# A change to a kernel

A Trainium2 kernel in raw Bass. Each change is traced through the code before it is run; then its result is given, and at the end why.

## The inputs

The reference program's inputs, by name, type and shape:

~~~text
x: float32 [8, 256, 256]
ctx_768: float32 [8, 77, 192]
L0_xattn_Wq: float32 [256, 256]
L0_xattn_bq: float32 [256]
L0_xattn_Wk: float32 [192, 256]
L0_xattn_bk: float32 [256]
L0_xattn_Wv: float32 [192, 256]
L0_xattn_bv: float32 [256]
L0_xattn_Wo: float32 [256, 256]
L0_xattn_bo: float32 [256]
L0_ffn_router_w: float32 [256, 8]
L0_ffn_router_b: float32 [8]
L0_ffn_expert_w: float32 [8, 256, 256]
L0_ffn_expert_b: float32 [8, 256]
~~~

## The kernel

This version passes the check below. Parts that the changes do not touch are left out, as marked.

~~~python
from contextlib import ExitStack
import numpy as np
import concourse.bass as bass
from concourse import mybir
ALU = mybir.AluOpType
ACT = mybir.ActivationFunctionType
F32 = mybir.dt.float32
BF16 = mybir.dt.bfloat16
I32 = mybir.dt.int32
U32 = mybir.dt.uint32
AX_X = mybir.AxisListType.X
P = 128
TWO_BF16_ONES = float(np.array([0x3F803F80], np.uint32).view(np.float32)[0])
def xattn_moe_kernel(nc, x, ctx_in, wq, bq, wk, bk, wv, bv, wo, bo, router_w, router_b, expert_w, expert_b, out):
    B, SQ, DM = x.shape
    _, SK, DC = ctx_in.shape
    NE = router_w.shape[1]
    HEADS = 16
    DH = DM // HEADS
    C = DM // P
    HC = P // DH
    T = SQ // P
    NT = B * T
    CC = 2
    DCC = DC // CC
    U = HEADS // 2
    HB = B // 2
    EPS = 1e-5
    QBLK, KBLK = (0, 0, 0, 1, 1, 2), (0, 1, 2, 0, 1, 0)
    NBLK = len(QBLK)
    QRING = 4
    SCALE = DH ** -0.5
    RB = B - 2
    RT = RB * T
    ST = RT + NE - 1
    XRING, YRING = 6, 4
    assert DM == 256 and SQ == 256 and T == 2 and C == 2 and B % 2 == 0
    x_v = x.rearrange("b (p i) d -> b p i d", i=T)
    out_v = out.rearrange("b (p i) d -> b p i d", i=T)
    q_dram = nc.dram_tensor("q_parts", (B, 3, DM, SQ), BF16, kind="Internal").ap()
    sorted_x = nc.dram_tensor("sorted_x", (ST * P, DM), F32, kind="Internal").ap()
    sorted_y = nc.dram_tensor("sorted_y", (ST * P, DM), F32, kind="Internal").ap()
    k_dram = nc.dram_tensor("k_parts", (3, DM, B * SK), BF16, kind="Internal").ap()
    with ExitStack() as ctx:
        def sb(name, shape, dt=F32):
            return ctx.enter_context(nc.sbuf_tensor(name, shape, dt))
        def sem(name):
            return ctx.enter_context(nc.semaphore(name))
        NBANK = 4
        bank = [ctx.enter_context(nc.psum_tensor(f"bank{i}", [P, 512], F32)) for i in range(NBANK)]
        s_ps = [ctx.enter_context(nc.psum_tensor(f"s_ps{i}", [P, 512], F32)) for i in range(2)]
        pv_ps = [ctx.enter_context(nc.psum_tensor(f"pv_ps{i}", [P, 512], F32)) for i in range(2)]
        ident = sb("ident", [P, P])
# ... lines 54 to 62 left out
        wk_sb = sb("wk_sb", [DCC, CC, DM])
        wv_sb = sb("wv_sb", [DCC, CC, DM])
        wo_sb = sb("wo_sb", [P, C, DM])
        wr_sb = sb("wr_sb", [P, C, NE])
        we_sb = sb("we_sb", [P, C, NE, DM])
        bq_sb = sb("bq_sb", [P, C])
        bq_s = sb("bq_s", [P, C])
        bk_sb = sb("bk_sb", [P, C])
        bv_sb = sb("bv_sb", [P, C])
        bv_bc = sb("bv_bc", [P, C, P])
        bo_sb = sb("bo_sb", [P, DM])
        br_sb = sb("br_sb", [P, NE])
        be_sb = sb("be_sb", [P, NE, DM])
        ctx_sb = sb("ctx_sb", [SK, B, DC])
        ctxT = sb("ctxT", [DCC, CC, B * SK])
        KROWS = NBLK * DH + 2
        kT = sb("kT", [P, C, B * SK])
        kr = sb("kr", [P, C, B * SK])
        kpart = sb("kpart", [P, 3, C, B * SK], BF16)
        kst = sb("kst", [KROWS, HEADS, B * SK], BF16)
        q32 = sb("q32", [P, C, SQ])
        qr = sb("qr", [P, C, SQ])
# ... lines 85 to 87 left out
        x_sb = sb("x_sb", [P, B, T, DM])
# ... lines 89 to 121 left out
        row_f = sb("row_f", [P, RT])
        row = sb("row", [P, RT], I32)
        past = sb("past", [1, ST, NE])
        exp_f = sb("exp_f", [1, ST])
        exp_of = sb("exp_of", [1, ST], I32)
        zeros = kr[:, 0, 0:DM]
        xs = [kpart[:].rearrange("p t c k -> p (t c k)").bitcast(F32)[:, n * DM:(n + 1) * DM] for n in range(XRING)]
        ys = [kT[:].rearrange("p c k -> p (c k)")[:, n * DM:(n + 1) * DM] for n in range(YRING)]
        xsT = [qr[:, n] for n in range(2)]
        names = ("zeroed ident sel vaug_z vaug_set kst_ones probs_z wq wk wv bcol ctx wo bo router we be bqs bvb "
                 "ctxT ctxT_sb kT kT_sb kh kr km kl kwr krd xT xT_sb q q_sb qh qr qm ql nmrow "
                 "v v_sb bn1 ag1 var1 rstd1 xn1 bvo bo2 xbias mx smax nmh nml nm nm_sb "
                 "scores exp pv pv_sb oT rec onorm aT aT_sb wo_ps x2 bn2 ag2 var2 rstd2 xn2 x2T x2T_sb "
                 "lg_ps lg oh all acc out "
                 "sort_c oh_z zeros zfill rank sortd st exp_of scattered xsT xsT_sb y y_sb comb").split()
        S = {n: sem("s_" + n) for n in names}
        s_qwr = [sem(f"s_qwr{i}") for i in range(2)]
        s_qrd = [sem(f"s_qrd{i}") for i in range(QRING)]
        s_xs = [sem(f"s_xs{i}") for i in range(XRING)]
        s_ys = [sem(f"s_ys{i}") for i in range(YRING)]
        s_back = [sem(f"s_back{b}") for b in range(RB)]
        s_biased = [sem(f"s_biased{i}") for i in range(NT - RT)]
        s_rt = [sem(f"s_rt{i}") for i in range(3)]
        s_gate = [sem(f"s_gate{i}") for i in range(3)]
        s_elg = [sem(f"s_elg{i}") for i in range(3)]
        def group(t0):
            return 0 if t0 == 0 else 1 + (t0 - RT) // T
        s_xload = [sem(f"s_xload{b}") for b in range(B)]
        FRONT, MAXI, BACK = 3, 1, -1
        STEPS = range(-FRONT, B)
        def valid(b):
            return 0 <= b < B
# ... lines 154 to 167 left out
        G = NE // 2
        E, L = B - 2, B - 1
        EARLY = 7
        TAIL = [("x2T", E, 0), ("oT", L, 0), ("oT", L, 1), ("lg", E, 0), ("all", 0, 0), ("aT", L, 0), ("all", 1, 0),
                ("wo", L, 0), *[("all", g, 0) for g in range(2, EARLY)], *[("tile", n, 0) for n in range(4)],
                ("x2T", L, 0), ("tile", 4, 0), ("tile", 5, 0), ("lg", L, 0), *[("tile", n, 0) for n in range(6, ST)],
                *[("all", g, 0) for g in range(EARLY, 2 * G * T)]]
        def biases_at(j):
            kind, n, _ = j
            if kind == "all" and n < G:
                return [(RT + 1, 2 * n), (RT + 1, 2 * n + 1)]
            if kind == "all" and n < 2 * G:
                return [(RT, 2 * (n - G)), (RT, 2 * (n - G) + 1)]
            if kind == "tile" and 6 <= n < 6 + NE:
                return [(RT + 2, n - 6)]
            if kind == "all" and 2 * G <= n < 3 * G:
                return [(RT + 3, 2 * (n - 2 * G)), (RT + 3, 2 * (n - 2 * G) + 1)]
            return []
        order = [j for step in STEPS for u in range(U) for j in jobs_at(step, u)]
        order += [j for j in TAIL if j[0] != "tile"]
        bank_of = {j: bank[n % NBANK] for n, j in enumerate(order)}
        before = {j: (order[n - NBANK] if n >= NBANK else None) for n, j in enumerate(order)}
        def freed_by(job):
            kind, b, k = job
            return {"mx": (S["smax"], 8 * b + k + 1), "nm": (S["nm_sb"], b + 1), "wo": (S["x2"], b + 1),
                    "x2T": (S["x2T_sb"], b + 1), "lg": (S["lg"], b + 1), "oT": (S["onorm"], T * b + k + 1),
                    "aT": (S["aT_sb"], b + 1), "xT": (S["xT_sb"], b + 1), "q": (S["q_sb"], C * (b + 1)),
                    "v": (S["v_sb"], b + 1), "rank": (S["sortd"], 5), "all": (S["acc"], 2 * (b + 1)),
                    "bvo": (S["bo2"], 1)}[kind]
        block = ctx.enter_context(nc.Block())
        @block.sync
        def _(sp):
            sp.dma_start(x_sb[:, 0], x_v[0]).then_inc(s_xload[0], 16)
            sp.dma_start(wq_sb[:], wq.rearrange("(c p) n -> p c n", p=P)).then_inc(S["wq"], 16)
            for b in range(1, 4):
                sp.dma_start(x_sb[:, b], x_v[b]).then_inc(s_xload[b], 16)
            sp.dma_start(wo_sb[:], wo.rearrange("(c p) n -> p c n", p=P)).then_inc(S["wo"], 16)
            sp.dma_start(bo_sb[:], bo.unsqueeze(0).broadcast_to([P, DM])).then_inc(S["bo"], 16)
            sp.wait_ge(S["kl"], 1)
            sp.dma_start(k_dram.rearrange("t (c p) k -> p t c k", p=P), kpart[:]).then_inc(S["kwr"], 16)
            sp.wait_ge(S["kwr"], 16)
            for i, part in enumerate(KBLK):
                sp.dma_start(kst[i * DH:(i + 1) * DH],
                             k_dram[part].rearrange("(h d) k -> d h k", d=DH)).then_inc(S["krd"], 16)
            for b in range(4, B):
                sp.dma_start(x_sb[:, b], x_v[b]).then_inc(s_xload[b], 16)
            for step in STEPS:
                m, f = step + MAXI, step + FRONT
                if valid(m):
                    sp.wait_ge(S["nm_sb"], m + 1)
                    if m >= QRING:
                        sp.wait_ge(S["scores"], U * (m - QRING + 1))
                    for a in range(2):
                        sp.dma_start(qst[NBLK * DH + a:NBLK * DH + a + 1, m % QRING],
                                     nmaxT[a * HEADS:(a + 1) * HEADS, :]).then_inc(S["nmrow"], 16)
                if valid(f):
                    sp.wait_ge(S["ql"], f + 1)
                    sp.dma_start(q_dram[f].rearrange("t (c p) s -> p t c s", p=P), qpart[:, f % 2]).then_inc(s_qwr[f % 2], 16)
                    if f >= QRING:
                        sp.wait_ge(S["scores"], U * (f - QRING + 1))
                    sp.wait_ge(s_qwr[f % 2], 16 * (f // 2 + 1))
                    for i, part in enumerate(QBLK):
                        sp.dma_start(qst[i * DH:(i + 1) * DH, f % QRING],
                                     q_dram[f, part].rearrange("(h d) s -> d h s", d=DH)).then_inc(s_qrd[f % QRING], 16)
                e = step + 1
                if 0 <= e < NE:
                    sp.dma_start(we_sb[:, :, e], expert_w[e].rearrange("(c p) n -> p c n", p=P)).then_inc(S["we"], 16)
                    sp.dma_start(be_sb[:, e], expert_b[e:e + 1].broadcast_to([P, DM])).then_inc(S["be"], 16)
                    t0, t1 = -(-ST * e // NE), -(-ST * (e + 1) // NE)
                    if e == 0:
                        sp.wait_ge(S["zeros"], 1)
                    sp.dma_start(sorted_x.rearrange("(t p) d -> p t d", p=P)[:, t0:t1],
                                 zeros.unsqueeze(1).broadcast_to([P, t1 - t0, DM])).then_inc(S["zfill"], 16)
            sp.wait_ge(S["scattered"], 16 * RT)
            for n in range(ST + XRING - 1):
# ... lines 243 to 251 left out
            sp.wait_ge(s_biased[0], NE)
            sp.dma_start(out_v[E], x_sb[:, E]).then_inc(S["out"], 16)
            for b in range(RB):
                sp.wait_ge(S["comb"], T * (b + 1))
                sp.dma_start(out_v[b], x_sb[:, b]).then_inc(S["out"], 16)
            for i in range(T):
                sp.wait_ge(S["acc"], NE * (T + i + 1))
                sp.dma_start(out_v[L][:, i], x_sb[:, L, i]).then_inc(S["out"], 16)
            sp.wait_ge(S["out"], 16 * (B - 1 + T))
        @block.gpsimd
        def _(pool):
            g = nc.gpsimd
            g.memset(ident[:], 0.0).then_inc(S["zeroed"], 1)
            g.memset(identb[:], 0.0).then_inc(S["zeroed"], 1)
            g.memset(minus_half[:], -0.5).then_inc(S["zeroed"], 1)
            pool.wait_ge(S["zeroed"], 3)
            for m in (ident, identb):
                g.affine_select(out=m[:], in_=m[:], compare_op=ALU.not_equal, fill=1.0, base=0,
                                pattern=[[-1, P]], channel_multiplier=1).then_inc(S["ident"], 1)
            g.iota(iota_e[:], pattern=[[1, NE]], base=0, channel_multiplier=0,
                   allow_small_or_imprecise_dtypes=True).then_inc(S["ident"], 1)
            g.memset(before_me[:], 1.0).then_inc(S["sort_c"], 1)
            g.memset(all_ones[:], 1.0).then_inc(S["sort_c"], 1)
            g.memset(upto[:], 1.0).then_inc(S["sort_c"], 1)
            g.memset(oh[:], 0.0).then_inc(S["oh_z"], 1)
            g.iota(iota_t[:], pattern=[[1, ST]], base=0, channel_multiplier=0,
                   allow_small_or_imprecise_dtypes=True).then_inc(S["sort_c"], 1)
            g.iota(iota_rows[:], pattern=[[P, RT]], base=0, channel_multiplier=0,
                   allow_small_or_imprecise_dtypes=True).then_inc(S["sort_c"], 1)
            pool.wait_ge(S["sort_c"], 5)
            g.affine_select(out=before_me[:], in_=before_me[:], compare_op=ALU.is_gt, fill=0.0, base=0,
                            pattern=[[1, P]], channel_multiplier=-1).then_inc(S["sort_c"], 1)
            g.affine_select(out=upto[:], in_=upto[:], compare_op=ALU.is_ge, fill=0.0, base=0,
                            pattern=[[1, NE], [-1, NE]], channel_multiplier=0).then_inc(S["sort_c"], 1)
            def norm1(b):
                pool.wait_ge(S["var1"], b + 1)
                g.tensor_tensor(rstd[:, b, :], mv[:, b, :, 1], minus_half[:], ALU.pow).then_inc(S["rstd1"], 1)
                pool.wait_ge(S["rstd1"], b + 1)
                if b >= 1:
                    pool.wait_ge(S["xT"], b)
                for i in range(T):
                    g.tensor_scalar(xn[:, i], x_sb[:, b, i], mv[:, b, i, 0:1], rstd[:, b, i:i + 1],
                                    ALU.add, ALU.mult).then_inc(S["xn1"], 1)
            def norm2(k):
                pool.wait_ge(S["var2"], k + 1)
                g.tensor_tensor(rstd2[:, k, :], mv2[:, k, :, 1], minus_half[:], ALU.pow).then_inc(S["rstd2"], 1)
                pool.wait_ge(S["rstd2"], k + 1)
                for i in range(T):
                    g.tensor_scalar(xn2[:, k, i], x_sb[:, k, i], mv2[:, k, i, 0:1], rstd2[:, k, i:i + 1],
                                    ALU.add, ALU.mult).then_inc(S["xn2"], 1)
            norm1(0)
            g.memset(vaug[:], 0.0).then_inc(S["vaug_z"], 1)
            pool.wait_ge(S["vaug_z"], 1)
            g.memset(vaug[:, :, :, DH:DH + 1], 1.0).then_inc(S["vaug_set"], 1)
            for step in STEPS:
                k, f = step + BACK, step + FRONT
                if step >= 0 and valid(step):
                    pool.wait_ge(S["bo2"], 1)
                    pool.wait_ge(S["xn1"], T * (step + 1))
                    g.tensor_tensor(x_sb[:, step], x_sb[:, step], bo_sb[:].unsqueeze(1).broadcast_to([P, T, DM]),
                                    ALU.add).then_inc(S["xbias"], 1)
                if valid(f + 1):
                    norm1(f + 1)
                if valid(f):
                    pool.wait_ge(S["qm"], f + 1)
                    g.tensor_tensor(qpart[:, f % 2, 2], qr[:], qpart[:, f % 2, 1], ALU.subtract).then_inc(S["ql"], 1)
                if valid(k):
                    norm2(k)
            pool.wait_ge(S["sortd"], 7)
            pool.wait_ge(S["zfill"], 16 * NE)
            pool.wait_ge(S["xn2"], RT)
            for t in range(RT):
                g.indirect_dma_start(sorted_x[:, :], bass.IndirectOffsetOnAxis(ap=row[:, t:t + 1].bitcast(U32), axis=0),
                                     xn2[:, t // T, t % T], None).then_inc(S["scattered"], 16)
            norm2(L)
            for n in range(YRING):
                pool.wait_ge(s_ys[n], 16 * len(range(n, ST, YRING)))
            pool.wait_ge(S["scattered"], 16 * RT)
            for t in range(RT):
                g.indirect_dma_start(xn2[:, t // T, t % T], None, sorted_y[:, :],
                                     bass.IndirectOffsetOnAxis(ap=row[:, t:t + 1].bitcast(U32), axis=0)).then_inc(s_back[t // T], 16)
        @block.scalar
        def _(act):
            a = nc.scalar
            act.dma_start(ctx_sb[:], ctx_in.rearrange("b s d -> s b d")).then_inc(S["ctx"], 16)
            act.dma_start(wk_sb[:], wk.rearrange("(c p) n -> p c n", p=DCC)).then_inc(S["wk"], 16)
            for bias, bias_sb in ((bk, bk_sb), (bq, bq_sb), (bv, bv_sb)):
                act.dma_start(bias_sb[:], bias.rearrange("(c p) -> p c", p=P),
                              allow_slow_non_contiguous=True).then_inc(S["bcol"], 16)
            act.dma_start(wv_sb[:], wv.rearrange("(c p) n -> p c n", p=DCC)).then_inc(S["wv"], 16)
            act.dma_start(wr_sb[:], router_w.rearrange("(c p) n -> p c n", p=P)).then_inc(S["router"], 16)
            act.dma_start(br_sb[:], router_b.unsqueeze(0).broadcast_to([P, NE])).then_inc(S["router"], 16)
            act.wait_ge(S["bcol"], 48)
            a.mul(bq_s[:], bq_sb[:], SCALE).then_inc(S["bqs"], 1)
            a.copy(bv_bc[:], bv_sb[:].unsqueeze(2).broadcast_to([P, C, P])).then_inc(S["bvb"], 1)
            for n in range(4):
                c, half = n // 2, n % 2
                act.wait_ge(S["ctxT"], n + 1)
                a.copy(ctxT[:, c, half * HB * SK:(half + 1) * HB * SK],
                       bank[n][0:DCC, 0:HB * SK]).then_inc(S["ctxT_sb"], 1)
            kbanks = [*s_ps, *pv_ps]
            for n in range(4):
                half, m = n // 2, n % 2
                act.wait_ge(S["kT"], n + 1)
                a.activation(kT[:, m, half * HB * SK:(half + 1) * HB * SK], kbanks[n][:, 0:HB * SK], ACT.Identity,
                             bias=bk_sb[:, m:m + 1]).then_inc(S["kT_sb"], 1)
            act.wait_ge(S["kT_sb"], 4)
            a.copy(kpart[:, 0], kT[:]).then_inc(S["kh"], 1)
            act.wait_ge(S["bqs"], 1)
            def take_xT(b):
                act.wait_ge(S["xT"], b + 1)
                if b >= 1:
                    act.wait_ge(S["q"], b)
                a.copy(xnT[:].rearrange("p c s -> p (c s)"), bank_of["xT", b, 0][:]).then_inc(S["xT_sb"], 1)
            def take_q(b):
                act.wait_ge(S["q"], b + 1)
                if b >= 1:
                    act.wait_ge(S["qr"], b)
                for m in range(C):
                    a.activation(q32[:, m], bank_of["q", b, 0][:, m * SQ:(m + 1) * SQ], ACT.Identity,
                                 bias=bq_s[:, m:m + 1], scale=SCALE).then_inc(S["q_sb"], 1)
                act.wait_ge(S["q_sb"], C * (b + 1))
                if b >= 2:
                    act.wait_ge(s_qwr[b % 2], 16 * (b // 2))
                a.copy(qpart[:, b % 2, 0], q32[:]).then_inc(S["qh"], 1)
            def take_v(b):
                act.wait_ge(S["v"], b + 1)
                if b == 0:
                    act.wait_ge(S["vaug_set"], 1)
                a.copy(vaug[0:SK, b, :, 0:DH],
                       bank_of["v", b, 0][0:SK, 0:DM].rearrange("p (h e) -> p h e", e=DH)).then_inc(S["v_sb"], 1)
            def take_nm(b):
                act.wait_ge(S["nm"], b + 1)
                if b >= 1:
                    act.wait_ge(S["nmrow"], 32 * b)
                a.copy(nmaxT[:], bank_of["nm", b, 0][0:2 * HEADS, 0:P].bitcast(BF16)).then_inc(S["nm_sb"], 1)
            def take_pv(b, half):
                act.wait_ge(S["pv"], 4 * b + 2 * half + 2)
                if b >= 1:
                    act.wait_ge(S["oT"], T * b)
                a.copy(rawT[:, 2 * half:2 * half + 2, :].rearrange("p q s -> p (q s)"), pv_ps[half][:]).then_inc(S["pv_sb"], 1)
            def take_aT(b):
                act.wait_ge(S["aT"], b + 1)
                if b >= 1:
                    act.wait_ge(S["wo_ps"], b)
                a.copy(attnT[:].rearrange("p c s -> p (c s)"), bank_of["aT", b, 0][:]).then_inc(S["aT_sb"], 1)
            def take_x2T(b):
                act.wait_ge(S["x2T"], b + 1)
                if b >= 2:
                    act.wait_ge(S["lg_ps"], b - 1)
                a.copy(xn2T[:, :, b % 2, :],
                       bank_of["x2T", b, 0][:].rearrange("p (c s) -> p c s", c=C)).then_inc(S["x2T_sb"], 1)
            def take_xsT(n):
                act.wait_ge(S["xsT"], n + 1)
                if n >= 2:
                    act.wait_ge(S["y"], n - 1)
                a.copy(xsT[n % 2], s_ps[n % 2][:, 0:DM]).then_inc(S["xsT_sb"], 1)
            def exp_logits(t0, t1):
                act.wait_ge(s_rt[group(t0)], 2)
                a.activation(elg[:, t0:t1], lgm[:, t0:t1], ACT.Exp).then_inc(s_elg[group(t0)], 1)
            for step in STEPS:
                m, f, k = step + MAXI, step + FRONT, step + BACK
                for u in range(U):
                    if valid(step):
                        n = U * step + u
                        act.wait_ge(S["scores"], n + 1)
                        if n == 0:
                            act.wait_ge(S["probs_z"], 1)
                        if n >= 4:
                            act.wait_ge(S["pv"], (n - 4) // 2 + 1)
                        a.activation(probs[0:SK, n % 4].rearrange("p r s -> p (r s)"), s_ps[n % 2][0:SK, :],
                                     ACT.Exp).then_inc(S["exp"], 1)
# ... lines 424 to 461 left out
        def _(dve):
            v = nc.vector
            def moments(b, stats_, mv_, n):
                for i in range(T):
                    v.bn_stats(stats_[:, b, i, :], x_sb[:, b, i, :]).then_inc(S["bn" + n], 1)
                for i in range(T):
                    dve.wait_ge(S["bn" + n], T * b + i + 1)
                    v.bn_aggr(mv_[:, b, i, :], stats_[:, b, i, :]).then_inc(S["ag" + n], 1)
                dve.wait_ge(S["ag" + n], T * (b + 1))
                v.tensor_scalar(mv_[:, b, :, 1], mv_[:, b, :, 1], EPS, None, ALU.add)
                v.tensor_scalar(mv_[:, b, :, 0], mv_[:, b, :, 0], -1.0, None, ALU.mult).then_inc(S["var" + n], 1)
            def first_moments(b):
                dve.wait_ge(s_xload[b], 16)
                moments(b, stats, mv, "1")
            def key_parts():
                dve.wait_ge(S["kh"], 1)
                v.tensor_tensor(kr[:], kT[:], kpart[:, 0], ALU.subtract).then_inc(S["kr"], 1)
                dve.wait_ge(S["kr"], 1)
                v.tensor_copy(kpart[:, 1], kr[:]).then_inc(S["km"], 1)
                dve.wait_ge(S["km"], 1)
                v.tensor_tensor(kpart[:, 2], kr[:], kpart[:, 1], ALU.subtract).then_inc(S["kl"], 1)
            def query_parts(b):
                dve.wait_ge(S["qh"], b + 1)
                if b >= 1:
                    dve.wait_ge(S["ql"], b)
                v.tensor_tensor(qr[:], q32[:], qpart[:, b % 2, 0], ALU.subtract).then_inc(S["qr"], 1)
                dve.wait_ge(S["qr"], b + 1)
                v.tensor_copy(qpart[:, b % 2, 1], qr[:]).then_inc(S["qm"], 1)
            def maxima(b, parts):
                for k in parts:
                    i, grp = k // 4, k % 4
                    dve.wait_ge(S["mx"], 8 * b + k + 1)
                    if b >= 1 and k == 0:
                        dve.wait_ge(S["nml"], b)
                    v.tensor_reduce(smax[:, i, 4 * grp:4 * grp + 4],
                                    bank_of["mx", b, k][:, 0:4 * SK].rearrange("p (h k) -> p h k", k=SK),
                                    AX_X, ALU.max).then_inc(S["smax"], 1)
            def neg_max(b):
                dve.wait_ge(S["smax"], 8 * (b + 1))
                if b >= 1:
                    dve.wait_ge(S["nm"], b)
                v.tensor_scalar(nmax[:, :, 0:HEADS], smax[:], -1.0, None, ALU.mult).then_inc(S["nmh"], 1)
                dve.wait_ge(S["nmh"], b + 1)
                v.scalar_tensor_tensor(out=nmax[:, :, HEADS:2 * HEADS], in0=smax[:], scalar=-1.0,
                                       in1=nmax[:, :, 0:HEADS], op0=ALU.mult, op1=ALU.subtract).then_inc(S["nml"], 1)
            def divide(b):
                for i in range(T):
# ... lines 509 to 511 left out
                    if n >= T:
                        dve.wait_ge(S["onorm"], n - T + 1)
                    v.reciprocal(rden[:, i], heads[:, :, DH]).then_inc(S["rec"], 1)
                    dve.wait_ge(S["rec"], n + 1)
                    if b >= 1:
                        dve.wait_ge(S["aT"], b)
                    v.tensor_tensor(attn[:, i].rearrange("p (h e) -> p h e", e=DH), heads[:, :, 0:DH],
                                    rden[:, i].unsqueeze(2).broadcast_to([P, HEADS, DH]), ALU.mult).then_inc(S["onorm"], 1)
            def residual(b):
                dve.wait_ge(S["wo_ps"], b + 1)
                dve.wait_ge(S["xbias"], b + 1)
                v.tensor_tensor(x_sb[:, b], bank_of["wo", b, 0][:].rearrange("p (i d) -> p i d", i=T),
                                x_sb[:, b], ALU.add).then_inc(S["x2"], 1)
                dve.wait_ge(S["x2"], b + 1)
                moments(b, stats2, mv2, "2")
            def logits(b):
                dve.wait_ge(S["lg_ps"], b + 1)
                v.tensor_tensor(lg[:, T * b:T * b + T],
                                bank_of["lg", b, 0][:, 0:T * NE].rearrange("p (i e) -> p i e", i=T),
                                br_sb[:].unsqueeze(1).broadcast_to([P, T, NE]), ALU.add).then_inc(S["lg"], 1)
            def route(t0, t1):
                n, rt = t1 - t0, s_rt[group(t0)]
                dve.wait_ge(S["lg"], t1 // T)
                dve.wait_ge(S["ident"], 3)
                v.tensor_reduce(lmx[:, t0:t1], lg[:, t0:t1], AX_X, ALU.max).then_inc(rt, 1)
                dve.wait_ge(rt, 1)
                v.tensor_tensor(lgm[:, t0:t1], lg[:, t0:t1], lmx[:, t0:t1].unsqueeze(2).broadcast_to([P, n, NE]),
                                ALU.subtract).then_inc(rt, 1)
                dve.wait_ge(rt, 2)
                v.tensor_scalar(cand[:, t0:t1], lgm[:, t0:t1], 0.0, float(NE), ALU.is_lt, ALU.mult).then_inc(rt, 1)
# ... lines 542 to 550 left out
            def gates(t0, t1):
                gt = s_gate[group(t0)]
                dve.wait_ge(s_elg[group(t0)], 1)
                v.tensor_reduce(gate[:, t0:t1], elg[:, t0:t1], AX_X, ALU.add).then_inc(gt, 1)
                dve.wait_ge(gt, 1)
                v.reciprocal(gate[:, t0:t1], gate[:, t0:t1]).then_inc(gt, 1)
                dve.wait_ge(gt, 2)
                if t0 >= RT:
                    v.tensor_tensor(ohg[:, t0:t1], ohg[:, t0:t1], gate[:, t0:t1].unsqueeze(2).broadcast_to([P, t1 - t0, NE]),
                                    ALU.mult).then_inc(gt, 1)
                    dve.wait_ge(gt, 3)
            def sort():
# ... lines 563 to 565 left out
                v.tensor_tensor(over[:], rank[:, RT].unsqueeze(2).broadcast_to([P, NE, RT]),
                                iota_rows[:].unsqueeze(1).broadcast_to([P, NE, RT]), ALU.is_gt).then_inc(S["sortd"], 1)
                dve.wait_ge(S["sortd"], 1)
                v.tensor_reduce(tiles_of[:], over[:], AX_X, ALU.add).then_inc(S["sortd"], 1)
# ... lines 570 to 574 left out
                dve.wait_ge(S["sortd"], 4)
                v.tensor_tensor(start_tile[:], end_tile[:], tiles_of[:], ALU.subtract).then_inc(S["st"], 1)
                dve.wait_ge(S["st"], 1)
                v.scalar_tensor_tensor(out=row_e[:], in0=start_tile[:].unsqueeze(1).broadcast_to([P, RT, NE]),
# ... lines 579 to 585 left out
                v.tensor_tensor(past[:], iota_t[0:1].unsqueeze(2).broadcast_to([1, ST, NE]),
                                end_tile[0:1].unsqueeze(1).broadcast_to([1, ST, NE]), ALU.is_ge).then_inc(S["st"], 1)
                dve.wait_ge(S["st"], 3)
                v.tensor_reduce(exp_f[:], past[:], AX_X, ALU.add).then_inc(S["st"], 1)
                dve.wait_ge(S["st"], 4)
                v.tensor_scalar(exp_of[:], exp_f[:], float(NE - 1), None, ALU.min).then_inc(S["exp_of"], 1)
            def expert_of(n):
                return v.value_load(exp_of[0:1, n:n + 1], min_val=0, max_val=NE - 1)
            def take_y(n, e):
                if n >= YRING:
                    dve.wait_ge(s_ys[n % YRING], 16 * (n // YRING))
                dve.wait_ge(S["y"], n + 1)
                v.tensor_tensor(ys[n % YRING].unsqueeze(1), pv_ps[n % 2][:, 0:DM].unsqueeze(1),
                                be_sb[:, bass.ds(e, 1), :], ALU.add).then_inc(S["y_sb"], 1)
            first_moments(0)
            v.memset(probs[64:P], 0.0).then_inc(S["probs_z"], 1)
            v.memset(kst[NBLK * DH:KROWS].rearrange("p h k -> p (h k)").bitcast(F32), TWO_BF16_ONES).then_inc(S["kst_ones"], 1)
            for step in STEPS:
                m, f, k = step + MAXI, step + FRONT, step + BACK
                if valid(m):
                    maxima(m, range(0, 4))
                if k == 1:
                    dve.wait_ge(S["router"], 32)
                if step == RB + 1:
                    logits(k - 1)
                if valid(k):
                    divide(k)
                if valid(m):
                    maxima(m, range(4, 8))
                    neg_max(m)
                if f == 0:
                    key_parts()
                    dve.wait_ge(S["kl"], 1)
                    v.memset(zeros, 0.0).then_inc(S["zeros"], 1)
                if valid(f + 1):
                    first_moments(f + 1)
                if valid(f):
                    query_parts(f)
                if valid(k - 1) and step != RB + 1:
                    logits(k - 1)
                if step == RB + 1:
                    route(0, RT)
                    dve.wait_ge(S["oh_z"], 1)
                    v.tensor_copy(oh[:, 0:RT], ohg[:, 0:RT]).then_inc(S["oh"], 1)
                if valid(k):
                    residual(k)
                if step == RB + 1:
                    sort()
                if step == -2:
                    dve.wait_ge(S["bvo"], 1)
                    dve.wait_ge(S["bo"], 16)
                    v.tensor_tensor(bo_sb[:], bank_of["bvo", 0, 0][:, 0:DM], bo_sb[:], ALU.add).then_inc(S["bo2"], 1)
            def add_bias(t, e):
                if e:
                    dve.wait_ge(s_biased[t - RT], e)
                if t == RT and e == 0:
                    dve.wait_ge(S["acc"], NE)
                y = x_sb[:, t // T, t % T]
                v.scalar_tensor_tensor(out=y, in0=be_sb[:, e], scalar=ohg[:, t, e:e + 1], in1=y,
                                       op0=ALU.mult, op1=ALU.add).then_inc(s_biased[t - RT], 1)
# ... lines 646 to 660 left out
            def combine(t):
                y = x_sb[:, t // T, t % T]
                dve.wait_ge(s_back[t // T], 16 * T)
                v.scalar_tensor_tensor(out=y, in0=xn2[:, t // T, t % T], scalar=gate[:, t:t + 1], in1=y,
                                       op0=ALU.mult, op1=ALU.add).then_inc(S["comb"], 1)
            combined = iter(range(RT))
            dve.wait_ge(S["be"], 16 * NE)
            dve.wait_ge(S["exp_of"], 1)
            for j in TAIL:
# ... lines 670 to 692 left out
            for t in combined:
                combine(t)
        @block.tensor
        def _(pe):
            m_ = nc.tensor.matmul
            transpose = nc.tensor.transpose
            pe.wait_ge(S["ident"], 3)
            pe.wait_ge(S["ctx"], 16)
            for n in range(4):
                c, half = n // 2, n % 2
                for b in range(HB):
                    last = transpose(bank[n][0:DCC, b * SK:(b + 1) * SK],
                                     ctx_sb[:, half * HB + b, c * DCC:(c + 1) * DCC], ident[0:SK, 0:SK])
                last.then_inc(S["ctxT"], 1)
            kbanks = [*s_ps, *pv_ps]
            pe.wait_ge(S["wk"], 16)
            for n in range(4):
                half, m = n // 2, n % 2
                pe.wait_ge(S["ctxT_sb"], half + 3)
                for c in range(CC):
                    last = m_(kbanks[n][:, 0:HB * SK], wk_sb[:, c, m * P:(m + 1) * P],
                              ctxT[:, c, half * HB * SK:(half + 1) * HB * SK], start=(c == 0), stop=(c == CC - 1))
                last.then_inc(S["kT"], 1)
            pe.wait_ge(S["wv"], 16)
            pe.wait_ge(S["wq"], 16)
            pe.wait_ge(S["ctxT_sb"], 4)
            def job(j):
                kind, b, k = j
                dst = bank_of[j]
                if before[j] is not None:
                    pe.wait_ge(*freed_by(before[j]))
                if kind == "xT":
                    pe.wait_ge(S["xn1"], T * (b + 1))
                    for c in range(C):
                        for i in range(T):
                            last = transpose(dst[:, c * SQ + i * P:c * SQ + (i + 1) * P],
                                             xn[:, i, c * P:(c + 1) * P], ident[:])
                    last.then_inc(S["xT"], 1)
                elif kind == "q":
                    pe.wait_ge(S["xT_sb"], b + 1)
                    for m in range(C):
                        for c in range(C):
# ... lines 735 to 742 left out
                elif kind == "bvo":
                    pe.wait_ge(S["bvb"], 1)
                    pe.wait_ge(S["wo"], 16)
                    for c in range(C):
                        last = m_(dst[:, 0:DM], bv_bc[:, c], wo_sb[:, c], start=(c == 0), stop=(c == C - 1))
                    last.then_inc(S["bvo"], 1)
                elif kind == "mx":
                    i, h0 = k // 4, 4 * (k % 4)
                    pe.wait_ge(s_qrd[b % QRING], 16 * NBLK * (b // QRING + 1))
                    for j4 in range(4):
                        last = m_(dst[:, j4 * SK:(j4 + 1) * SK], qst[0:NBLK * DH, b % QRING, h0 + j4, i * P:(i + 1) * P],
# ... lines 754 to 787 left out
                elif kind == "all":
                    if b == 0:
                        pe.wait_ge(S["we"], 16 * NE)
                    t, e2 = RT + b // G, b % G
                    for c in range(C):
# ... lines 793 to 810 left out
            def scores(b, u):
                n = U * b + u
                if n >= 2:
                    pe.wait_ge(S["exp"], n - 1)
                if u == 0:
                    pe.wait_ge(S["nmrow"], 32 * (b + 1))
                for r in range(2):
                    last = m_(s_ps[n % 2][0:SK, r * SQ:(r + 1) * SQ], kst[:, 2 * u + r, b * SK:(b + 1) * SK],
                              qst[:, b % QRING, 2 * u + r, :], start=True, stop=True)
                last.then_inc(S["scores"], 1)
            def weighted(g):
                b, q = g // 4, g % 4
                pe.wait_ge(S["exp"], 2 * g + 2)
                if g >= 4:
                    pe.wait_ge(S["pv_sb"], g // 2 - 1)
                for j in range(4):
                    last = m_(pv_ps[q // 2][32 * j:32 * j + 32, (q % 2) * SQ:(q % 2 + 1) * SQ], vaug[:, b, 4 * q + j, :],
                              probs[:, (2 * g + j // 2) % 4, j % 2, :], start=True, stop=True)
                last.then_inc(S["pv"], 1)
            def turn(n):
                pe.wait_ge(s_xs[n % XRING], 16 * (n // XRING + 1))
                if n >= 2:
                    pe.wait_ge(S["xsT_sb"], n - 1)
                for c in range(C):
                    last = transpose(s_ps[n % 2][:, c * P:(c + 1) * P],
                                     xs[n % XRING][:, c * P:(c + 1) * P], ident[:])
                last.then_inc(S["xsT"], 1)
            def expert(n, e):
                pe.wait_ge(S["xsT_sb"], n + 1)
                if n >= 2:
                    pe.wait_ge(S["y_sb"], n - 1)
                for c in range(C):
                    last = m_(pv_ps[n % 2][:, 0:DM], xsT[n % 2][:, c * P:(c + 1) * P],
                              we_sb[:, c, bass.ds(e, 1), :], start=(c == 0), stop=(c == C - 1))
                last.then_inc(S["y"], 1)
            for step in STEPS:
                if step == -MAXI:
                    pe.wait_ge(S["krd"], 16 * NBLK)
                if step == 0:
                    pe.wait_ge(S["kst_ones"], 1)
                    pe.wait_ge(S["router"], 32)
                for u in range(U):
                    if valid(step):
                        scores(step, u)
                    g = 4 * step + u // 2 - 1
                    if u % 2 == 0 and 0 <= g < 4 * B:
                        weighted(g)
# ... lines 858 to 874 left out
_INS = ['x', 'ctx_768', 'L0_xattn_Wq', 'L0_xattn_bq', 'L0_xattn_Wk', 'L0_xattn_bk', 'L0_xattn_Wv', 'L0_xattn_bv',
        'L0_xattn_Wo', 'L0_xattn_bo', 'L0_ffn_router_w', 'L0_ffn_router_b', 'L0_ffn_expert_w', 'L0_ffn_expert_b']
_OUTS = [((8, 256, 256), 'float32')]
def kernel(**inputs):
# ... lines 879 to 884 left out
    for name in _INS:
        a = _np.ascontiguousarray(inputs[name])
        arrays[f"in_{name}_dram"] = a
        args.append(nc.dram_tensor(f"in_{name}_dram", a.shape, _mybir.dt.from_np(a.dtype), kind="ExternalInput").ap())
    for i, (shape, dtype) in enumerate(_OUTS):
        dt = _mybir.dt.from_np(_np.dtype(dtype))
        args.append(nc.dram_tensor(f"out_{i}_dram", shape, dt, kind="ExternalOutput").ap())
# ... lines 892 to 896 left out
~~~

## The check

Each version is built for the chip and then run in the instruction-level simulator with its race detector on. The run must end, and the outputs must be finite and agree with the reference within bounds. A version can fail by a data race, a semaphore race, a deadlock, NaN or inf, wrong values, a read of memory that it has not written, or a refusal by the build. The simulator fills memory that was never written with NaN and refuses most reads of bytes that still belong to an earlier tile.

## Change 1, to the kernel above

~~~diff
--- before.py
+++ after.py
@@ -128,8 +128,8 @@
         xs = [kpart[:].rearrange("p t c k -> p (t c k)").bitcast(F32)[:, n * DM:(n + 1) * DM] for n in range(XRING)]
         ys = [kT[:].rearrange("p c k -> p (c k)")[:, n * DM:(n + 1) * DM] for n in range(YRING)]
         xsT = [qr[:, n] for n in range(2)]
-        names = ("zeroed ident sel vaug_z vaug_set kst_ones probs_z wq wk wv bcol ctx wo bo router we be bqs bvb "
-                 "ctxT ctxT_sb kT kT_sb kh kr km kl kwr krd xT xT_sb q q_sb qh qr qm ql nmrow "
+        names = ("zeroed ident sel vaug_z vaug_set kst_ones probs_z wq wk wv bk bcol ctx wo bo router we be bqs bvb "
+                 "ctxT ctxT_sb kT kT_sb kh kr km kl xT xT_sb q q_sb qh qr qm ql nmrow "
                  "v v_sb bn1 ag1 var1 rstd1 xn1 bvo bo2 xbias mx smax nmh nml nm nm_sb "
                  "scores exp pv pv_sb oT rec onorm aT aT_sb wo_ps x2 bn2 ag2 var2 rstd2 xn2 x2T x2T_sb "
                  "lg_ps lg oh all acc out "
@@ -137,6 +137,8 @@
         S = {n: sem("s_" + n) for n in names}
         s_qwr = [sem(f"s_qwr{i}") for i in range(2)]
         s_qrd = [sem(f"s_qrd{i}") for i in range(QRING)]
+        s_kwr = [sem(f"s_kwr{i}") for i in range(2)]
+        s_krd = [sem(f"s_krd{i}") for i in range(2)]
         s_xs = [sem(f"s_xs{i}") for i in range(XRING)]
         s_ys = [sem(f"s_ys{i}") for i in range(YRING)]
         s_back = [sem(f"s_back{b}") for b in range(RB)]
@@ -194,23 +196,35 @@
                     "aT": (S["aT_sb"], b + 1), "xT": (S["xT_sb"], b + 1), "q": (S["q_sb"], C * (b + 1)),
                     "v": (S["v_sb"], b + 1), "rank": (S["sortd"], 5), "all": (S["acc"], 2 * (b + 1)),
                     "bvo": (S["bo2"], 1)}[kind]
+        def half_keys(half):
+            return slice(half * HB * SK, (half + 1) * HB * SK)
         block = ctx.enter_context(nc.Block())
         @block.sync
         def _(sp):
+            def key_rows(half):
+                ks = half_keys(half)
+                sp.wait_ge(S["kl"], half + 1)
+                for t in range(3):
+                    sp.dma_start(k_dram[t, :, ks].rearrange("(c p) k -> p c k", p=P), kpart[:, t, :, ks]).then_inc(s_kwr[half], 16)
+                sp.wait_ge(s_kwr[half], 48)
+                for i, part in enumerate(KBLK):
+                    sp.dma_start(kst[i * DH:(i + 1) * DH, :, ks],
+                                 k_dram[part, :, ks].rearrange("(h d) k -> d h k", d=DH)).then_inc(s_krd[half], 16)
             sp.dma_start(x_sb[:, 0], x_v[0]).then_inc(s_xload[0], 16)
+            sp.dma_start(bk_sb[:], bk.rearrange("(c p) -> p c", p=P), allow_slow_non_contiguous=True).then_inc(S["bk"], 16)
             sp.dma_start(wq_sb[:], wq.rearrange("(c p) n -> p c n", p=P)).then_inc(S["wq"], 16)
-            for b in range(1, 4):
-                sp.dma_start(x_sb[:, b], x_v[b]).then_inc(s_xload[b], 16)
+            for bias, bias_sb in ((bq, bq_sb), (bv, bv_sb)):
+                sp.dma_start(bias_sb[:], bias.rearrange("(c p) -> p c", p=P),
+                             allow_slow_non_contiguous=True).then_inc(S["bcol"], 16)
+            sp.dma_start(wv_sb[:], wv.rearrange("(c p) n -> p c n", p=DCC)).then_inc(S["wv"], 16)
+            sp.dma_start(x_sb[:, 1], x_v[1]).then_inc(s_xload[1], 16)
             sp.dma_start(wo_sb[:], wo.rearrange("(c p) n -> p c n", p=P)).then_inc(S["wo"], 16)
             sp.dma_start(bo_sb[:], bo.unsqueeze(0).broadcast_to([P, DM])).then_inc(S["bo"], 16)
-            sp.wait_ge(S["kl"], 1)
-            sp.dma_start(k_dram.rearrange("t (c p) k -> p t c k", p=P), kpart[:]).then_inc(S["kwr"], 16)
-            sp.wait_ge(S["kwr"], 16)
-            for i, part in enumerate(KBLK):
-                sp.dma_start(kst[i * DH:(i + 1) * DH],
-                             k_dram[part].rearrange("(h d) k -> d h k", d=DH)).then_inc(S["krd"], 16)
-            for b in range(4, B):
+            for b in range(2, 4):
                 sp.dma_start(x_sb[:, b], x_v[b]).then_inc(s_xload[b], 16)
+            sp.dma_start(wr_sb[:], router_w.rearrange("(c p) n -> p c n", p=P)).then_inc(S["router"], 16)
+            sp.dma_start(br_sb[:], router_b.unsqueeze(0).broadcast_to([P, NE])).then_inc(S["router"], 16)
+            key_rows(0)
             for step in STEPS:
                 m, f = step + MAXI, step + FRONT
                 if valid(m):
@@ -229,6 +243,10 @@
                     for i, part in enumerate(QBLK):
                         sp.dma_start(qst[i * DH:(i + 1) * DH, f % QRING],
                                      q_dram[f, part].rearrange("(h d) s -> d h s", d=DH)).then_inc(s_qrd[f % QRING], 16)
+                if f == 1:
+                    key_rows(1)
+                    for b in range(4, B):
+                        sp.dma_start(x_sb[:, b], x_v[b]).then_inc(s_xload[b], 16)
                 e = step + 1
                 if 0 <= e < NE:
                     sp.dma_start(we_sb[:, :, e], expert_w[e].rearrange("(c p) n -> p c n", p=P)).then_inc(S["we"], 16)
@@ -303,6 +321,9 @@
             g.memset(vaug[:], 0.0).then_inc(S["vaug_z"], 1)
             pool.wait_ge(S["vaug_z"], 1)
             g.memset(vaug[:, :, :, DH:DH + 1], 1.0).then_inc(S["vaug_set"], 1)
+            pool.wait_ge(S["vaug_set"], 1)
+            g.memset(kst[NBLK * DH:KROWS].rearrange("p h k -> p (h k)").bitcast(F32), TWO_BF16_ONES).then_inc(S["kst_ones"], 1)
+            pool.wait_ge(S["kst_ones"], 1)
             for step in STEPS:
                 k, f = step + BACK, step + FRONT
                 if step >= 0 and valid(step):
@@ -335,28 +356,22 @@
             a = nc.scalar
             act.dma_start(ctx_sb[:], ctx_in.rearrange("b s d -> s b d")).then_inc(S["ctx"], 16)
             act.dma_start(wk_sb[:], wk.rearrange("(c p) n -> p c n", p=DCC)).then_inc(S["wk"], 16)
-            for bias, bias_sb in ((bk, bk_sb), (bq, bq_sb), (bv, bv_sb)):
-                act.dma_start(bias_sb[:], bias.rearrange("(c p) -> p c", p=P),
-                              allow_slow_non_contiguous=True).then_inc(S["bcol"], 16)
-            act.dma_start(wv_sb[:], wv.rearrange("(c p) n -> p c n", p=DCC)).then_inc(S["wv"], 16)
-            act.dma_start(wr_sb[:], router_w.rearrange("(c p) n -> p c n", p=P)).then_inc(S["router"], 16)
-            act.dma_start(br_sb[:], router_b.unsqueeze(0).broadcast_to([P, NE])).then_inc(S["router"], 16)
-            act.wait_ge(S["bcol"], 48)
+            for n in range(4):
+                half, c = n // 2, n % 2
+                act.wait_ge(S["ctxT"], n + 1)
+                a.copy(ctxT[:, c, half_keys(half)], bank[n][0:DCC, 0:HB * SK]).then_inc(S["ctxT_sb"], 1)
+            def take_keys(half):
+                act.wait_ge(S["bk"], 16)
+                for m in range(C):
+                    act.wait_ge(S["kT"], C * half + m + 1)
+                    a.activation(kT[:, m, half_keys(half)], [*s_ps, *pv_ps][C * half + m][:, 0:HB * SK], ACT.Identity,
+                                 bias=bk_sb[:, m:m + 1]).then_inc(S["kT_sb"], 1)
+                act.wait_ge(S["kT_sb"], C * (half + 1))
+                a.copy(kpart[:, 0, :, half_keys(half)], kT[:, :, half_keys(half)]).then_inc(S["kh"], 1)
+            take_keys(0)
+            act.wait_ge(S["bcol"], 32)
             a.mul(bq_s[:], bq_sb[:], SCALE).then_inc(S["bqs"], 1)
             a.copy(bv_bc[:], bv_sb[:].unsqueeze(2).broadcast_to([P, C, P])).then_inc(S["bvb"], 1)
-            for n in range(4):
-                c, half = n // 2, n % 2
-                act.wait_ge(S["ctxT"], n + 1)
-                a.copy(ctxT[:, c, half * HB * SK:(half + 1) * HB * SK],
-                       bank[n][0:DCC, 0:HB * SK]).then_inc(S["ctxT_sb"], 1)
-            kbanks = [*s_ps, *pv_ps]
-            for n in range(4):
-                half, m = n // 2, n % 2
-                act.wait_ge(S["kT"], n + 1)
-                a.activation(kT[:, m, half * HB * SK:(half + 1) * HB * SK], kbanks[n][:, 0:HB * SK], ACT.Identity,
-                             bias=bk_sb[:, m:m + 1]).then_inc(S["kT_sb"], 1)
-            act.wait_ge(S["kT_sb"], 4)
-            a.copy(kpart[:, 0], kT[:]).then_inc(S["kh"], 1)
             act.wait_ge(S["bqs"], 1)
             def take_xT(b):
                 act.wait_ge(S["xT"], b + 1)
@@ -411,6 +426,8 @@
                 a.activation(elg[:, t0:t1], lgm[:, t0:t1], ACT.Exp).then_inc(s_elg[group(t0)], 1)
             for step in STEPS:
                 m, f, k = step + MAXI, step + FRONT, step + BACK
+                if f == 1:
+                    take_keys(1)
                 for u in range(U):
                     if valid(step):
                         n = U * step + u
@@ -473,13 +490,14 @@
             def first_moments(b):
                 dve.wait_ge(s_xload[b], 16)
                 moments(b, stats, mv, "1")
-            def key_parts():
-                dve.wait_ge(S["kh"], 1)
-                v.tensor_tensor(kr[:], kT[:], kpart[:, 0], ALU.subtract).then_inc(S["kr"], 1)
-                dve.wait_ge(S["kr"], 1)
-                v.tensor_copy(kpart[:, 1], kr[:]).then_inc(S["km"], 1)
-                dve.wait_ge(S["km"], 1)
-                v.tensor_tensor(kpart[:, 2], kr[:], kpart[:, 1], ALU.subtract).then_inc(S["kl"], 1)
+            def key_parts(half):
+                ks = half_keys(half)
+                dve.wait_ge(S["kh"], half + 1)
+                v.tensor_tensor(kr[:, :, ks], kT[:, :, ks], kpart[:, 0, :, ks], ALU.subtract).then_inc(S["kr"], 1)
+                dve.wait_ge(S["kr"], half + 1)
+                v.tensor_copy(kpart[:, 1, :, ks], kr[:, :, ks]).then_inc(S["km"], 1)
+                dve.wait_ge(S["km"], half + 1)
+                v.tensor_tensor(kpart[:, 2, :, ks], kr[:, :, ks], kpart[:, 1, :, ks], ALU.subtract).then_inc(S["kl"], 1)
             def query_parts(b):
                 dve.wait_ge(S["qh"], b + 1)
                 if b >= 1:
@@ -599,7 +617,6 @@
                                 be_sb[:, bass.ds(e, 1), :], ALU.add).then_inc(S["y_sb"], 1)
             first_moments(0)
             v.memset(probs[64:P], 0.0).then_inc(S["probs_z"], 1)
-            v.memset(kst[NBLK * DH:KROWS].rearrange("p h k -> p (h k)").bitcast(F32), TWO_BF16_ONES).then_inc(S["kst_ones"], 1)
             for step in STEPS:
                 m, f, k = step + MAXI, step + FRONT, step + BACK
                 if valid(m):
@@ -614,13 +631,15 @@
                     maxima(m, range(4, 8))
                     neg_max(m)
                 if f == 0:
-                    key_parts()
+                    key_parts(0)
                     dve.wait_ge(S["kl"], 1)
                     v.memset(zeros, 0.0).then_inc(S["zeros"], 1)
                 if valid(f + 1):
                     first_moments(f + 1)
                 if valid(f):
                     query_parts(f)
+                if f == 1:
+                    key_parts(1)
                 if valid(k - 1) and step != RB + 1:
                     logits(k - 1)
                 if step == RB + 1:
@@ -699,20 +718,20 @@
             pe.wait_ge(S["ident"], 3)
             pe.wait_ge(S["ctx"], 16)
             for n in range(4):
-                c, half = n // 2, n % 2
+                half, c = n // 2, n % 2
                 for b in range(HB):
                     last = transpose(bank[n][0:DCC, b * SK:(b + 1) * SK],
                                      ctx_sb[:, half * HB + b, c * DCC:(c + 1) * DCC], ident[0:SK, 0:SK])
                 last.then_inc(S["ctxT"], 1)
-            kbanks = [*s_ps, *pv_ps]
             pe.wait_ge(S["wk"], 16)
-            for n in range(4):
-                half, m = n // 2, n % 2
-                pe.wait_ge(S["ctxT_sb"], half + 3)
-                for c in range(CC):
-                    last = m_(kbanks[n][:, 0:HB * SK], wk_sb[:, c, m * P:(m + 1) * P],
-                              ctxT[:, c, half * HB * SK:(half + 1) * HB * SK], start=(c == 0), stop=(c == CC - 1))
-                last.then_inc(S["kT"], 1)
+            def keys(half):
+                pe.wait_ge(S["ctxT_sb"], 2 * (half + 1))
+                for m in range(C):
+                    for c in range(CC):
+                        last = m_([*s_ps, *pv_ps][C * half + m][:, 0:HB * SK], wk_sb[:, c, m * P:(m + 1) * P],
+                                  ctxT[:, c, half_keys(half)], start=(c == 0), stop=(c == CC - 1))
+                    last.then_inc(S["kT"], 1)
+            keys(0)
             pe.wait_ge(S["wv"], 16)
             pe.wait_ge(S["wq"], 16)
             pe.wait_ge(S["ctxT_sb"], 4)
@@ -845,7 +864,11 @@
                 last.then_inc(S["y"], 1)
             for step in STEPS:
                 if step == -MAXI:
-                    pe.wait_ge(S["krd"], 16 * NBLK)
+                    pe.wait_ge(s_krd[0], 16 * NBLK)
+                if step == HB - MAXI:
+                    pe.wait_ge(s_krd[1], 16 * NBLK)
+                if step == 1 - FRONT:
+                    keys(1)
                 if step == 0:
                     pe.wait_ge(S["kst_ones"], 1)
                     pe.wait_ge(S["router"], 32)
~~~

### Trace

**Step 1. Hunks in order.**
- Names: `bk` added, `kwr` and `krd` dropped; new lists `s_kwr[2]`, `s_krd[2]`.
- `half_keys(half)`: a column slice of HB*SK keys.
- Sync: `key_rows(half)` splits the `kpart`→`k_dram`→`kst` trip by half. Loads of `bk, bq, bv, wv, wr, br` move here, and x loads are reordered. `key_rows(1)` and x 4..7 go to f == 1.
- Pool: takes over the `kst` ones memset.
- Scalar: ctxT copies run half-major, `take_keys(0)` precedes the bias work, and `take_keys(1)` is at f == 1; `bcol` wait 48→32.
- Vector: `key_parts(half)`, with half 1 after `query_parts(1)`; its ones memset is gone.
- Tensor: ctx transposes half-major, `keys(0)` before the loop, `keys(1)` at step -2, and split `s_krd` waits.

**Step 2. Sizes.** The output shape gives B = 8, so HB = 4. DM = 256, DH = 16, C = 2, NBLK = 6. `ys` takes 4*256 = 1024 columns out of `kT`, which has 2*8*SK of them, so SK ≥ 64. A half is then at least 256 columns, and 4*SK must fit a 512-word bank.

**Step 3. Semaphore counts and names.** Each `s_kwr[half]` gets three increments of 16, and `sp.wait_ge(s_kwr[half], 48)` is their total. Each `s_krd[half]` gets six, and PE waits for 16*6 = 96. These are full sums, as the Trainium skill requires in its DMA page: only the full count says the data landed. `bcol` now has two DMAs and a wait of 32; `bk` has one and a wait of 16; `router` still has two and waits of 32. Semaphores: the names string went from 92 to 91, and the lists from 43 to 47, giving 138. No count is off.

**Step 4. ctxT order.** PE fills bank[0..3] as (half0,c0), (half0,c1), (half1,c0), (half1,c1). The scalar copies use the same `half, c = n // 2, n % 2`. `keys(0)` waits for `ctxT_sb` 2, both chunks of half 0; `keys(1)` waits for 4. The later reuse of bank[0..3] by jobs still stands behind `pe.wait_ge(S["ctxT_sb"], 4)`.

**Step 5. PSUM for keys.** `keys(0)` writes s_ps[0], s_ps[1] and `kT` becomes 1, 2; `keys(1)` writes pv_ps[0], pv_ps[1] and `kT` becomes 3, 4. The scalar waits are 1, 2, then 3, 4, and each reads the bank just finished while PE writes the other. Could scores overwrite s_ps before it is read? `scores(0,0)` waits for `nmrow` 32, which follows `nm_sb` 1, which the scalar engine issues after `take_keys(1)` has waited for `kT_sb` 4. Both bank pairs are free by then. `weighted` waits for `exp` besides.

**Step 6. kT, kpart, kr by half.** Scalar writes `kT` half 0, waits for `kT_sb` 2, copies to `kpart[:, 0]`, and raises `kh` to 1. Vector waits for `kh` 1, then `kr` 1, `km` 1, and raises `kl` to 1. Half 1 runs with 4 and then 2 throughout. Can `take_keys(1)` collide with vector or DMA still reading half 0? Columns [0, HB*SK) and [HB*SK, 2*HB*SK) share no byte in any c row.

**Step 7. zeros.** `zeros = kr[:, 0, 0:DM]` is memset at f == 0, after `kl` 1. Then `key_parts(1)` writes `kr` again while `zeros` is still to be read by the zfill DMAs. Does it overwrite the zeros? It writes kr[:, c, HB*SK:2*HB*SK], which starts at column 256 or later by step 2; `zeros` ends at 256. With SK = 64 the two meet edge to edge. The memset likewise leaves half 1 alone, and half 0 of `kr` has no reader left after `kl` 1.

**Step 8. DRAM round trip.** Half 1's writes to `k_dram` go to other columns than half 0's reads. Half 1's writes into `kst` run while PE reads `kst` for b = 0..3, columns b*SK..(b+1)*SK, all below HB*SK. Batch 4 first appears in mx at m = 4, step 3, and `if step == HB - MAXI` waits for s_krd[1] there; `scores(4, ...)` comes at step 4. At step -1, m = 0, s_krd[0] is awaited. `jobs_at` is left out, but m = step + MAXI and the old wait at -MAXI agree. Shapes: write [128, 2, HB*SK], read [16, 16, HB*SK], three dims with a contiguous last run.

**Step 9. Ones on Pool.** `kst[96:98]` viewed as fp32 is an SBUF memset, legal on Pool, and no DMA touches those partitions since key rows end at 96. PE still waits for `kst_ones` 1 before scores; mx reads `kst` rows only up to 96 by its `qst[0:NBLK * DH` operand.

**Step 10. Moved loads.** `bk_sb` is read after `bk` 16, `bq_sb` and `bv_sb` after `bcol` 32, `wv_sb` after PE's `wv` wait. `wr_sb` and `br_sb` are issued before `key_rows(0)`, so step 0's `router` wait is met. `first_moments(3)` at step -1 needs x 3, issued before `key_rows(0)`; `first_moments(4)` at step 0 needs x 4, issued at SP step -2.

**Step 11. Cycles.** SP stops at `kl` 1, which needs PE `keys(0)`, scalar `take_keys(0)`, x 0, ctx, wk and bk, all issued earlier. At step -2 SP waits for `ql` 2, then `kl` 2. Vector gives `qr` and `qm` 2, then `key_parts(1)`; Pool gives `ql` from `qm` 2. `kh` 2 comes from the head of scalar step -2, after PE's head of step -2, which waits only for `ctxT_sb` 4. Could PE be stuck in step -3 on a bank that the scalar engine frees only after `take_keys(1)`? The first four jobs have `before` None, and the takes of a step sit in that step's loop; part of that loop and `jobs_at` are left out, and no printed line forms such a ring. `bo2` on Vector comes after `key_parts(1)`, but it already stood behind `query_parts(1)`, which needs later PE work.

**Step 12. Late aliases.** `xs` loads into `kpart` are issued on SP after its waits for s_kwr[1] 48 and `kl` 2. `ys` on `kT` is written by Vector itself, after `kh` 2 and its own `kr` 2, so no key reader is left.

**Step 13. Weighing.** No fault was found. The riskiest new access is `key_parts(1)` writing `kr` next to live `zeros`; `half_keys` starting at HB*SK ≥ 256 closes it. The remaining doubt is the unprinted job schedule around the step -2 waits. The forecast is that the version passes.

Verdict before the run: it passes the check (chance of passing: 87 in 100).

### Result

The version passed the check.

## Why change 1 passed

A near version failed with a data race:

~~~text
RaceCondition: Serialization hazard (Pool instruction with Q7 core 6 writing SBUF partitions 96-111 then Pool instruction with Q7 core 0 writing SBUF partitions 96-111): the earlier instruction is Pool instruction #23 and engine Pool is only synchronized with Pool instructions through #20 when the current instruction issues; two Q7 cores both reading, or both writing, the same 16 SBUF partitions at the same time can corrupt data and hang the Pool engine (seen on trn2 hardware). Make the Pool engine wait for the earlier instruction's completion before it issues the current one.
Earlier instruction:
[cut]
~~~

From that version to this one:

~~~diff
--- before.py
+++ after.py
@@ -320,7 +320,9 @@
             norm1(0)
             g.memset(vaug[:], 0.0).then_inc(S["vaug_z"], 1)
-            g.memset(kst[NBLK * DH:KROWS].rearrange("p h k -> p (h k)").bitcast(F32), TWO_BF16_ONES).then_inc(S["kst_ones"], 1)
             pool.wait_ge(S["vaug_z"], 1)
             g.memset(vaug[:, :, :, DH:DH + 1], 1.0).then_inc(S["vaug_set"], 1)
+            pool.wait_ge(S["vaug_set"], 1)
+            g.memset(kst[NBLK * DH:KROWS].rearrange("p h k -> p (h k)").bitcast(F32), TWO_BF16_ONES).then_inc(S["kst_ones"], 1)
+            pool.wait_ge(S["kst_ones"], 1)
             for step in STEPS:
                 k, f = step + BACK, step + FRONT
~~~

The easiest place to break was the `kst` ones memset moved to Pool. Its operand is rows `NBLK * DH` to `KROWS`, partitions 96 and 97. Cores of a Pool compute instruction count from the operand's start partition, so core 0 writes there, while core 6 serves 96-111 in an instruction starting at 0.

The GPSIMD page of the Trainium skill says consecutive Pool instructions are no barrier between cores. The message adds the deciding rule: two cores both writing the same 16 partitions unsynchronized can corrupt data and hang the engine.

In the near version this memset directly followed `g.memset(vaug[:], 0.0)`, with `vaug_z` awaited only afterwards. That is likely the pair named: the `vaug` memset stands three Pool instructions after the `rstd` one awaited through `rstd1`, matching #23 and #20.

In this version `pool.wait_ge(S["vaug_set"], 1)` precedes the memset, so the earlier full-height work is complete. `pool.wait_ge(S["kst_ones"], 1)` then holds back `norm1(1)` in the first loop trip. Removing only that second wait is not run. Before the change the memset ran on Vector, so it used no Q7 core.

On a chip. No chip run of this version is shown, and a pass in the simulator leaves that open.

The trace in hindsight. The forecast was right, but the deciding risk was missed. Step 9 calls the memset "legal on Pool" and checks DMA and PE, never the Pool instructions before and after it; neither new Pool wait is mentioned. Step 13 names `key_parts(1)` as "the riskiest new access"; the near version's message shows it was the `kst` memset.

No count is false: 92 to 91 names, 43 to 47 list semaphores, 138 in all, and SK ≥ 64 all recount. Step 5 (where `take_nm` is called), step 8 (`jobs_at`), step 9 (the `kst` operand of mx) and step 11 (part of the scalar loop) rest partly on left-out lines. The pass settles, for the simulator, step 11's doubt about a ring at step -2.

To carry over. When an instruction moves to Pool with an operand starting at a nonzero partition, work out which Q7 core serves each 16 partitions, counting from that start, and check for a completion wait both before it and after it against neighbours that start elsewhere.
